# A change to a kernel

A Trainium2 kernel in raw Bass. Each change is traced through the code before it is run; then its result is given, and at the end why.

## The inputs

From the reference program:

~~~python
kernel_name = 'mk_gnn_resnorm_d2_gnn_r8_2f79fb'
~~~

The reference program's inputs, by name, type and shape:

~~~text
x: float32 [6250, 96]
src: int32 [106250]
dst: int32 [106250]
edge_attr_96: float32 [106250, 96]
L0_gnn_W_pre: float32 [96, 96]
L0_gnn_b_pre: float32 [96]
L0_gnn_W1: float32 [96, 96]
L0_gnn_b1: float32 [96]
L0_gnn_W2: float32 [96, 96]
L0_gnn_b2: float32 [96]
L1_gnn_W_lin: float32 [96, 96]
L1_gnn_b_lin: float32 [96]
L1_gnn_W_root: float32 [96, 96]
L1_gnn_b_root: float32 [96]
~~~

## The kernel

This version passes the check below. Parts that the changes do not touch are left out, as marked.

~~~python
from contextlib import ExitStack
import concourse.bass as bass
from concourse import mybir
F32 = mybir.dt.float32
BF16 = mybir.dt.bfloat16
I32 = mybir.dt.int32
ALU = mybir.AluOpType
ACT = mybir.ActivationFunctionType
AX = mybir.AxisListType
P = 128
N_NODES, D = 6250, 96
N_EDGES = 106250
EPS = 1e-5
UT = 5
GU = 3
BODY_TILES = N_EDGES // P
REM = N_EDGES - BODY_TILES * P
UNITS = BODY_TILES // UT
TAILS = [P] * (BODY_TILES - UNITS * UT) + [REM]
ALL_UNITS = UNITS + 1
COLS = BODY_TILES + 1
WIDE = 22
GROUPS = WIDE + UNITS - WIDE * GU
GT = GU * UT
WIDE_COLS = WIDE * GT
LAST_COL = (UNITS - 1) * UT
WIN = 128
NARROW = 64
WINDOWS = -(-N_NODES // WIN)
GS, ES, MS = 8, 4, 5
EARLY = 5
EARLY_TILES = EARLY * UT
ROWS_AT = 12
CT = 4
CN = CT * P
NT = -(-N_NODES // P)
NP = NT * P
REST = N_NODES - (NT - 1) * P
WHOLE = tuple(range(0, NT, CT)) + (NT,)
FINE = (0,) + tuple(range(3, NT - 5, CT)) + (NT - 4, NT - 2, NT)
CHUNKS = len(WHOLE) - 1
CUTS = len(FINE) - 1
BATCHES = -(-EARLY_TILES // CT)
XT_AT = (0, 1, 4, 8, CHUNKS)
PHASES = (16, 8)
RATE, RATE_LAST = 1.25, (1.5, 2, 3, 3, 5, 8)
TWO_FROM = 8
LATER = 2
AHEAD = 108
SOONER = 156
TOGETHER = ALL_UNITS - 3
ZS = 2
LAST_BACKS = 2
BY_VECTOR = 2
WD = 5
NW = N_NODES // WD
PAIRS = NW // 2
PK = -(-PAIRS // P)
WK = 2 * PK
KC = NT * WD
BP = 4
BUILDS = -(-PAIRS // BP)
GW = 25
GD = GW * WD
STORES = N_NODES // GD
DN = 2 * GD
SPANS = N_NODES // DN
PS = 8
SPLIT = 12
UPPER = N_NODES - SPLIT * DN
FLAG_AT = 1
BUILD_AT = 3
BUILD_STEP = 0.65
CREDIT = (11.0, 14.0)
LEAST = ((124, 8), (ALL_UNITS - 12, 4), (ALL_UNITS, 2))
SETS = (0, 5, 10, 15, 20, 25, 30, 35, 40, 45, 48, 50)
FINALS = len(SETS) - 1
ROWS = (slice(0, GD // 16 * 16), slice(GD // 16 * 16, GD))
EAGER = 5
EAGER_SPANS = SETS[EAGER] // 2
LOADED = (0, 1, 2, 3, 7, 4, 5, 6)
LOAD_AT, LOAD_STEP = 116, 4
assert REM > 0 and UT * D <= 512 and EARLY <= GS and NW * WD == N_NODES
assert NT % CT == 1 and len(TAILS) == 1 and SETS[-1] == STORES and STORES % 2 == 0 and STORES * GD == N_NODES
assert UNITS % 2 == 0
assert CUTS - 1 == next(c for c in range(CUTS) if FINE[c] == NT - 2) and FINE[CUTS - 2] == NT - 4
def needed(c):
    part = min(FINE[c + 1] * P, N_NODES) / N_NODES
    edges = N_EDGES * part + 4.4 * (N_EDGES * part * (1 - part)) ** 0.5 + 20
    units = min(-(-int(edges) // (P * UT)), UNITS)
    return GROUPS if c == CUTS - 1 else group_of(units - 1) + 1
def group_of(u):
    return min(u // GU if u < WIDE * GU else WIDE + u - WIDE * GU, GROUPS - 1)
def by_bank(u):
    return u % 2 == 0 and u < AHEAD
def reach(g):
    return WIN if g < WIDE else NARROW
def first_unit(g):
    return g * GU if g < WIDE else WIDE * GU + g - WIDE
def last_unit(g):
    return UNITS if g == GROUPS - 1 else first_unit(g + 1) - 1
def sizes(u):
    return [P] * UT if u < UNITS else TAILS
def tiles_of_cut(c):
    return FINE[c + 1] - FINE[c]
def last_pair_of(k):
    return (k * GW + GW - 1) // 2
def span_end(e):
    return DN * e + DN
def span_chunk(e):
    return next(c for c in range(CUTS) if FINE[c + 1] * P >= span_end(e))
def phases_of(c):
    return [p for p in range(PHASES[0]) if c < TWO_FROM or p not in (3, 14, 15)]
def schedule():
    order, pieces, runs = [], [], []
    added = [min(last_unit(g) + (LATER if last_unit(g) < SOONER else 1), ALL_UNITS) for g in range(GROUPS)]
    steps = {u: [] for u in range(ALL_UNITS)}
    at = 0
    for c in range(CUTS - 1):
        at = max(at, added[needed(c) - 1] + (needed(c) <= WIDE))
        rate = RATE if c < CUTS - 7 else RATE_LAST[c - (CUTS - 7)]
        phases = phases_of(c)
        for i, p in enumerate(phases):
            steps[min(at + int(i / rate), UNITS)].append((p, c))
        at = at + int((len(phases) - 1) / rate) + 1
    known, summed, apart = 0, [0] * SPANS, [None] * SPANS
    stored = [ALL_UNITS] * STORES
    built = BUILD_AT + int((BUILDS - 1) * BUILD_STEP)
    open_run, waiting, credit = [], [], 0.0
    def upto(e):
        return min(known, CUTS - 2 if e < EAGER_SPANS else CUTS - 1)
    def begin(e):
        to = upto(e)
        is_apart = span_chunk(e) >= known
        takes = None if is_apart else apart[e]
        apart[e] = len(runs) if is_apart else None
        runs.append([e, None, is_apart, takes])
        return [(e, c, len(runs) - 1, c == summed[e], c == to - 1) for c in range(summed[e], to)]
    def emit_piece(u):
        e, c, r, first, last = open_run.pop(0)
        order.append(("piece", len(pieces)))
        pieces.append((e, c, r, first, last))
        runs[r][1] = len(pieces) - 1
        summed[e] = c + 1
        if last:
            waiting.append((u, r))
    def pick(u, least):
        best, most = None, least - 1
        for e in range(SPANS):
            ready = span_chunk(e) < known or e >= SPLIT
            if ready and stored[2 * e + 1] + 4 <= u:
                gain = FINE[upto(e)] - FINE[summed[e]]
                if gain > most:
                    best, most = e, gain
        return best
    def flush(u):
        while waiting and waiting[0][0] < u:
            order.append(("dense", waiting.pop(0)[1]))
    def next_piece(u, least):
        if not open_run:
            e = pick(u, least)
            if e is not None:
                while len(waiting) > 2:
                    order.append(("dense", waiting.pop(0)[1]))
                open_run.extend(begin(e))
        if open_run:
            emit_piece(min(u, UNITS))
    order += [("meta", 0), ("edges", 0)]
    for u in range(ALL_UNITS):
        if u < AHEAD:
            order += [("add", g) for g in range(WIDE, GROUPS) if added[g] == u]
            order.append(("unit", u))
        else:
            order.append(("sums", u))
        if u >= ALL_UNITS - GS:
            order.append(("back", u - (ALL_UNITS - GS)))
        if u == FLAG_AT:
            order.append(("flag", 0))
        order += [("add", g) for g in range(WIDE) if added[g] == u]
        flush(u)
        order += [("store", k) for k in range(STORES) if stored[k] == u]
        if u >= LOAD_AT and (u - LOAD_AT) % LOAD_STEP == 0 and (u - LOAD_AT) // LOAD_STEP < len(LOADED):
            order.append(("load", LOADED[(u - LOAD_AT) // LOAD_STEP]))
        credit += CREDIT[u > built]
        pairs = []
        for j in range(BUILDS):
            if BUILD_AT + int(j * BUILD_STEP) == u:
                order.append(("build", j))
                pairs += range(j * BP, min(j * BP + BP, PAIRS))
        slots = max(len(pairs), 2 * CT)
        for i in range(slots):
            for k, (p, c) in enumerate(steps[u]):
                if k * slots // len(steps[u]) == i:
                    order.append(("step0", p, c))
                    if p == phases_of(c)[-1]:
                        known = c + 1
            if i == 2 and u < UNITS and by_bank(u + 1):
                order.append(("edges", u + 1))
            if AHEAD <= u + 1 < ALL_UNITS:
                if i == 2:
                    order += [("add", g) for g in range(WIDE, GROUPS) if added[g] == u + 1]
                if i == 3 and u <= TOGETHER:
                    order.append(("hot", u + 1))
                elif i == 5 and u < TOGETHER:
                    order.append(("product", u + 1))
                elif i == 4 and u == TOGETHER:
                    order += [("product", u + 1), ("hot", u + 2), ("product", u + 2)]
            if i < len(pairs):
                order.append(("pair", pairs[i]))
                for k in range(STORES):
                    if last_pair_of(k) == pairs[i]:
                        stored[k] = u + 1
            if credit >= CT:
                was = len(pieces)
                if open_run or not (waiting and u <= built + 1):
                    next_piece(u, next(n for until, n in LEAST if u < until))
                if len(pieces) > was:
                    credit -= tiles_of_cut(pieces[-1][1])
                else:
                    credit = min(credit, 2.0 * CT)
    order += [("add", g) for g in range(GROUPS) if added[g] == ALL_UNITS]
    order += [("load", c) for c in range(FINALS) if c not in LOADED]
    order += [("back", c) for c in range(GS, FINALS - LAST_BACKS)]
    while open_run or pick(2 * ALL_UNITS, 1) is not None:
        next_piece(2 * ALL_UNITS, 1)
    flush(2 * ALL_UNITS)
    def step1(c, *ps):
        order.extend(("step1", p, c) for p in ps)
    step1(0, 0)
    behind = {5: ((1, 0), (0, 1), (1, 1)), 12: ((0, 2), (1, 2))}
    for p in phases_of(CUTS - 1):
        order.append(("step0", p, CUTS - 1))
        order.extend(("step1",) + step for step in behind.get(p, ()))
    order += [("back", c) for c in range(FINALS - LAST_BACKS, FINALS)]
    turned, done = ([x[2] for x in order if x[0:2] == ("step1", p)] for p in (0, 1))
    for c in range(FINALS + 2):
        if c < FINALS:
            if c not in turned:
                step1(c, 0)
            if c < EAGER and c not in done:
                step1(c, 1)
            step1(c, 2, 3)
# ... lines 243 to 247 left out
def build(nc, x, xT_in, src, dst, first, tile_first, tile_rows, edge, edge_tail, W_pre, b_pre, W1, b1, W2, b2,
          WlinT, b_lin, WrootT, b_root, out):
    with ExitStack() as ctx:
        def sb(name, shape, dt=F32):
            return ctx.enter_context(nc.sbuf_tensor(name, shape, dt))
        def sem(name):
            return ctx.enter_context(nc.semaphore(name))
        def sems(name):
            return [sem(name + "_r0"), sem(name + "_r1")]
        table = [nc.dram_tensor("table_h", (NP, D), F32).ap(),
                 nc.dram_tensor("table_t", (NP, D), F32).ap()]
        x2_hbm = nc.dram_tensor("x2_hbm", (NP, D), F32).ap()
        counts_hbm = nc.dram_tensor("counts_hbm", (STORES, P, NT * GD), BF16).ap()
# ... lines 261 to 273 left out
        def hot_b(j):
            return hots[:, j % 2, 0:BP * P * 2].rearrange("p (i b w) -> p i b w", i=BP, w=2)
        def hot_k(j):
            return hots[:, j % 2, BP * P * 2:].rearrange("p (i k w) -> p i k w", i=BP, w=2)
        def scratch(raw, q, dt=F32):
            return raw[:, q * WK * P:(q + 1) * WK * P].bitcast(dt).rearrange("p (k e) -> p k e", e=P)
# ... lines 280 to 284 left out
        valid, key = scratch(piece_raw, 0), scratch(piece_raw, 2)
        sumT = sb("sumT", [D + 1, NP + WIN])
        kb = sb("kb", [P, 2 * WK * P], BF16)
        srcs = sb("srcs", [P, COLS], I32)
# ... lines 289 to 292 left out
        ident = sb("ident", [P, P])
        iota = sb("iota", [P, 256])
        thr = sb("thr", [P, WK])
        tiles_below = sb("tiles_below", [P, PK])
# ... lines 297 to 304 left out
        gath = sb("gath", [P, GS * UT, D])
        edg = sb("edg", [P, ES, UT, D])
        msg = sb("msg", [P, MS, UT, D + 1])
        onehot = sb("onehot", [P, MS, UT, WIN])
        rooms = {c: room for room, sets in ((counts_raw[:], (0, 1, 2, 3, 7)), (hots_raw[:], (4, 5, 6)),
                                            (edg[:].rearrange("p s j d -> p (s j d)"), (8, 9, 10)))
                 for c in sets}
        taken_up = {}
        last_counts = []
        for c in range(FINALS):
# ... lines 315 to 317 left out
            taken_up[id(rooms[c])] = at + words
            last_counts.append(rooms[c][:, at:at + words].bitcast(BF16))
        colsT = sb("colsT", [D + 1, CN])
        xTc = sb("xTc", [D + 1, CN])
# ... lines 322 to 329 left out
        bns = sb("bns", [P, FINALS + 1, UT, 6])
        mean = sb("mean", [P, FINALS + 1, UT])
        gap = sb("gap", [P, FINALS + 1, UT])
        gap_sq = sb("gap_sq", [P, FINALS + 1, UT])
        spread = sb("spread", [P, FINALS + 1, UT])
        inv = sb("inv", [P, FINALS + 1, UT])
        shift = sb("shift", [P, FINALS + 1, UT])
        degs = sb("degs", [P, CT])
        by_degs = sb("by_degs", [P, CT])
        by_spread = sb("by_spread", [P, CT])
        eps_degs = sb("eps_degs", [P, FINALS + 1, UT])
        slot_idx = sb("slot_idx", [P, UT], I32)
        dst_f = sb("dst_f", [P, UT])
        extent = sb("extent", [P, 8])
        worst = sb("worst", [1, 4])
        flag = sb("flag", [1, 1], I32)
        def bank(name, shape):
            return ctx.enter_context(nc.psum_tensor(name, shape, F32))
        seg, seg_odd = bank("seg", [P, 512]), bank("seg_odd", [P, 512])
        edges_ps = bank("edges_ps", [P, 512])
        bank_a, bank_b = (bank(f"bank_{q}", [P, 512]) for q in "ab")
        bank_q = [bank(f"bank_q{q}", [P, 512]) for q in range(2)]
        counters = bank("counters", [P, 512])
        iota_ps = counters[:, 0:WIN]
        iota_b = counters[:, WIN:WIN + P].bitcast(BF16).rearrange("p (b w) -> p b w", w=2)
        iota_k = counters[:, WIN + P:WIN + P + KC].bitcast(BF16).rearrange("p (k w) -> p k w", w=2)
        s_pad = sem("s_pad")
        s_ones = sem("s_ones")
        s_init = sem("s_init")
        s_twice = sem("s_twice")
        s_identz = sem("s_identz")
        s_const = sem("s_const")
        s_zero = sem("s_zero")
        s_base = sem("s_base")
        s_xT = [sem(f"s_xT{q}") for q in range(4)]
        s_wpre = sem("s_wpre")
        s_src_early = sem("s_src_early")
# ... lines 367 to 374 left out
        s_turned = sem("s_turned")
        s_kb = sem("s_kb")
        s_hots = sem("s_hots")
        s_pair = sem("s_pair")
        s_kept = sem("s_kept")
# ... lines 380 to 395 left out
        s_gath = [sem(f"s_gath{s}") for s in range(GS)]
        s_edge = [sem(f"s_edge{s}") for s in range(ES)]
        s_msg = sem("s_msg")
        s_eps = sem("s_eps")
        s_oh = sem("s_oh")
        s_seg = sem("s_seg")
        s_add = sem("s_add")
# ... lines 403 to 441 left out
        s_mean = sems("s_mean")
        s_sum = sem("s_sum")
        s_mean_v = sem("s_mean_v")
        s_var = sems("s_var")
        s_sqrt = sems("s_sqrt")
        s_inv = sems("s_inv")
        order, pieces, runs, apart = schedule()
        def before(item, *of):
            return sum(1 for x in order[:order.index(item)] if x[0:len(of)] == of)
        def added_before(item):
            return before(item, "add")
        def sums_at(u):
            return order.index(("sums", u) if u >= AHEAD else ("unit", u))
        def rooted_before(item):
            return sum(1 for x in order[:order.index(item)] if x[0] == "step0" and x[1] == phases_of(x[2])[-1])
        last_pair = order.index(("pair", PAIRS - 1))
        one_bank = sum(1 for r in range(len(runs)) if any(
            x[2] == r and order.index(("piece", q)) < last_pair for q, x in enumerate(pieces)))
        last_copied = max(u for u in range(UNITS) if by_bank(u))
        two_banks = sum(1 for r in range(len(runs)) if any(
            x[2] == r and order.index(("piece", q)) < sums_at(last_copied + 1) for q, x in enumerate(pieces)))
        def bank_of(r):
            if r < one_bank:
                return 1
            return (r - one_bank) % 2 if r < two_banks else (r - two_banks) % 3
        def sums(r):
            return (bank_q[0], bank_q[1], edges_ps)[bank_of(r)]
        def run_before(r):
            return max((v for v in range(r) if bank_of(v) == bank_of(r)), default=None)
        def set_nodes(c):
            return slice(SETS[c] * GD, SETS[c + 1] * GD)
        def chunks_of(c):
            return sum(1 for f in range(CUTS) if FINE[f] * P < set_nodes(c).stop)
        def is_apart(k):
            return apart[k // 2] is not None
        def tiles_in(c, cuts=FINE):
            return cuts[c + 1] - cuts[c]
        def again_0(step):
            for c in range(CUTS):
                for p in phases_of(c):
                    step(p, CUTS + c, c)
        def again_1(step):
            for c in range(FINALS):
                for p in range(PHASES[1]):
                    step(p, FINALS + c, c)
        def out_before(n, c):
            each = 16 * len(ROWS)
            return each * (n // FINALS * len(range(c % ZS, FINALS, ZS)) + c // ZS)
        def back_count(n):
            return 16 * (n // FINALS + 1)
        def x_count(n):
            return 32 * (n + 1) + 16 * ((n + 1) // CUTS)
        def nodes_of(c, cuts=FINE):
            return slice(cuts[c] * P, cuts[c + 1] * P)
        def tiles_of(c, cuts=FINE):
            return slice(cuts[c], cuts[c + 1])
        def flat(a):
            return a.rearrange("p t d -> p (t d)")
        def rows_of(tab, c, cuts=FINE):
            return tab[nodes_of(c, cuts), :].rearrange("(t p) d -> p t d", p=P)
        def by_tile(bank, tiles, d=D):
            return bank[:, 0:tiles * d].rearrange("p (t d) -> p t d", d=d)
        def place_of(c):
            return (ALL_UNITS + c) % GS
        def back(c):
            if c >= GS:
                return msg[0:GD, c - GS, 0:tiles_in(c, SETS), 0:D]
            return gath[0:GD, place_of(c) * UT:place_of(c) * UT + tiles_in(c, SETS)]
        def by_rows(tab, c):
            return tab[set_nodes(c), :].rearrange("(t p) d -> p t d", p=GD)
        def by_vector(c):
            return c >= FINALS - BY_VECTOR
        def of_its_kind(n, c):
            return n // FINALS * BY_VECTOR + c - (FINALS - BY_VECTOR) if by_vector(c) else \
                n // FINALS * (FINALS - BY_VECTOR) + c
        def set_bank(c):
            return (bank_q[0], bank_q[1], edges_ps, seg, seg_odd, bank_a, bank_b)[c % 7]
        def group_sum(g):
            return (seg, seg_odd)[g % 2][0:D + 1, 0:reach(g)]
        def turned_set(c):
            return set_bank(c)[0:GD, 0:tiles_in(c, SETS) * (D + 1)].rearrange("p (t d) -> p t d", d=D + 1)
        def per_node(v, tiles):
            return v.unsqueeze(2).to_broadcast([P, tiles, D])
        def gathers_before(u):
            return sum(16 * len(sizes(v)) for v in range(EARLY, u + 1) if v % GS == u % GS)
        def edges_landed(u):
            return sum(16 * (1 if v < UNITS else len(TAILS)) for v in range(u + 1) if v % ES == u % ES)
        def batch(b):
            return range(b * CT, min((b + 1) * CT, EARLY_TILES))
        def second_bank(c):
            return bank_b if c >= TWO_FROM else bank_a
        def pair_bank(m):
            return (bank_q[0], bank_b)[m % 2]
        def pairs_in(j):
            return min(BP, PAIRS - j * BP)
        def slot_tiles(u):
            s = u % GS
            return slice(s * UT, s * UT + len(sizes(u)))
        def left_flag(eng):
            eng.wait_ge(s_flag, 1)
            reg = eng.alloc_register("left_flag")
            eng.reg_load(reg, flag[0:1, 0:1])
            return reg
        block = ctx.enter_context(nc.Block())
        @block.sync
        def _(sp):
# ... lines 548 to 552 left out
            sp.dma_start(dsts[:, 0:COLS - 1], dst[0]).then_inc(s_dst, 16)
            sp.dma_start(base[:], first.partition_broadcast(P)).then_inc(s_dst, 16)
            sp.dma_start(dsts[0:REM, COLS - 1:COLS], dst[1]).then_inc(s_dst, 16)
            sp.dma_start(srcs[:, EARLY_TILES:COLS - 1], src[0][:, EARLY_TILES:]).then_inc(s_src, 16)
            sp.dma_start(srcs[0:REM, COLS - 1:COLS], src[1]).then_inc(s_src, 16)
            def load_edges(u):
                s = u % ES
                if u < UNITS:
                    sp.dma_start(edg[:, s].rearrange("p j d -> p (j d)"),
                                 edge[u * P:(u + 1) * P, :]).then_inc(s_edge[s], 16)
                else:
                    for j, k in enumerate(TAILS):
                        sp.dma_start(edg[0:k, s, j, :], edge_tail[j * P:j * P + k, :]
                                     ).then_inc(s_edge[s], 16)
            def load_x(n, c):
                if n > 0:
                    sp.wait_ge(s_zx, n)
                whole = tiles_in(c) - (c == CUTS - 1)
                sp.dma_start(xc[:, 0:whole], x[FINE[c] * P:(FINE[c] + whole) * P, :].rearrange("(t p) d -> p t d", p=P)
                             ).then_inc(s_xc, 16)
                cols = min(tiles_in(c) * P, N_NODES - FINE[c] * P)
                sp.dma_start(xTc[0:D, 0:cols], xT_in[:, FINE[c] * P:FINE[c] * P + cols]).then_inc(s_xc, 16)
                if c == CUTS - 1:
                    sp.dma_start(xc[0:REST, whole], x[N_NODES - REST:N_NODES, :]).then_inc(s_xc, 16)
            for u in range(ES):
                load_edges(u)
            for c in range(CHUNKS):
# ... lines 580 to 590 left out
            def store_counts(k):
                sp.wait_ge(s_kept, last_pair_of(k) + 1)
                sp.dma_start(counts_hbm[k], counts[:, k % 2].rearrange("p a n -> p (a n)")
                             ).then_inc(s_store[k % 2], 16)
            def load_piece(q):
                e, c = pieces[q][:2]
                for s in range(2):
                    sp.wait_ge(s_store[s], 16 * (e + 1))
                if q >= PS:
                    sp.wait_ge(s_used, q - PS + 1)
                cols = slice(FINE[c] * GD, FINE[c + 1] * GD)
                sp.dma_start(piece[:, q % PS, :, 0:tiles_in(c) * GD],
                             counts_hbm[2 * e:2 * e + 2, :, cols].rearrange("h b n -> b h n")
                             ).then_inc(s_piece[q % PS], 16)
            def load_last(c):
# ... lines 606 to 612 left out
                else:
                    sp.wait_ge(s_msg, ALL_UNITS)
                cols = slice(FINE[CUTS - 2 if c < EAGER else CUTS - 1] * GD, NT * GD)
                sp.dma_start(last_counts[c].rearrange("p (h n) -> p h n", n=cols.stop - cols.start),
                             counts_hbm[SETS[c]:SETS[c + 1], :, cols].rearrange("h b n -> b h n")
                             ).then_inc(s_load[c], 16)
            def load_back(n, c):
                sp.wait_ge(s_xr, 16 * (n // FINALS * CUTS + chunks_of(c)))
                if c >= GS and n < FINALS:
                    sp.wait_ge(s_seg, GROUPS)
                elif n < FINALS:
                    sp.wait_ge(s_msg, ALL_UNITS - GS + c + 1)
                else:
                    sp.wait_ge(s_ladd[1], ALL_UNITS * WINDOWS + 1)
                sp.dma_start(back(c), by_rows(x2_hbm, c)).then_inc(s_back[c], 16)
            def step_0(p, n, c):
                tiles = tiles_in(c)
                if p == 0 and n >= CUTS:
                    load_x(n, c)
                if p == 6 and n < CUTS - 1:
                    load_x(n + 1, c + 1)
                if p == 11:
                    sp.wait_ge(s_x2, n + 1)
                    sp.dma_start(rows_of(x2_hbm, c), xr[:, 0:tiles, 0:D]).then_inc(s_xr, 16)
                if p == 13 and n >= CUTS:
                    sp.wait_ge(s_t, n + 1)
                    sp.dma_start(rows_of(table[1], c), z[:, 1, 0:tiles]).then_inc(s_shipped, 16)
            def step_1(p, n, c):
                if p == 0 and n >= FINALS:
                    load_back(n, c)
                if p == 7 and c < FINALS - 1:
                    sp.wait_ge(s_y, n + 1)
                    if by_vector(c):
                        sp.wait_ge(s_y_rest, of_its_kind(n, c) + 1)
                    else:
                        sp.wait_ge(s_y_pool, of_its_kind(n, c) + 1)
                    rows = by_rows(out, c)
                    for part in ROWS:
                        sp.dma_start(rows[part], back(c)[part]).then_inc(s_out[c % ZS], 16)
            stores_sent, loaded, ahead = 0, 0, PS
            for item in order:
                what = item[0]
                if what in ("unit", "product"):
                    if item[1] + ES < ALL_UNITS:
                        sp.wait_ge(s_msg, item[1] + 1)
                        load_edges(item[1] + ES)
                elif what == "store":
# ... lines 660 to 693 left out
        def _(pool):
# ... lines 695 to 720 left out
            for u in range(EARLY, ALL_UNITS):
                if u >= GS:
                    pool.wait_ge(s_msg, u - GS + 1)
                for j, k in enumerate(sizes(u)):
                    t = u * UT + j
# ... lines 726 to 745 left out
            def last_tile(n, c):
                t = tiles_in(c, SETS) - 1
                row = back(c)[:, t, :]
                pool.wait_ge(s_shift, n + 1)
                pool.tensor_scalar(row, row, inv[0:GD, c + 1, t:t + 1], shift[0:GD, c + 1, t:t + 1],
                                   ALU.mult, ALU.add).then_inc(s_y_pool, 1)
            def final_by_pool(n):
                for c in range(FINALS - BY_VECTOR + 2):
                    if c < FINALS - BY_VECTOR:
                        mean_and_var(n + c, c)
                    if c >= 2:
                        last_tile(n + c - 2, c - 2)
# ... lines 758 to 779 left out
        def _(act):
# ... lines 781 to 791 left out
            for b in range(BATCHES + 1):
                if b < BATCHES:
                    act.wait_ge(s_xrows_turned, b + 1)
                    cols = slice(0, len(batch(b)) * P)
                    act.copy((x2T, y1)[b % 2][0:D, cols], bank_a[0:D, cols]).then_inc(s_xrows_kept, 1)
                if b > 0:
                    c = CHUNKS + b - 1
# ... lines 799 to 803 left out
            def keep_windows():
                for q in range(5):
                    act.wait_ge(s_turned, q + 1)
                    turned = (bank_q[0], bank_q[1], edges_ps, bank_a, bank_b)[q][:]
                    act.copy(kb[:, q * 512:(q + 1) * 512].rearrange("e (k p w) -> e k w p", k=2, w=2),
                             turned.rearrange("e (k w p) -> e k w p", k=2, w=2)).then_inc(s_kb, 1)
            def keep_pair(m):
                counted = pair_bank(m)[:, 0:2 * KC].rearrange("p (w a n) -> p a w n", w=2, n=WD)
                (k, i), (k_last, _) = divmod(2 * m, GW), divmod(2 * m + 1, GW)
                act.wait_ge(s_pair, m + 1)
                if (i == 0 or k_last != k) and k_last >= 2:
                    act.wait_ge(s_store[k_last % 2], 16 * (k_last // 2))
                if k_last == k:
                    act.copy(counts[:, k % 2, :, i * WD:(i + 2) * WD].rearrange("p a (w n) -> p a w n", w=2), counted
                             ).then_inc(s_kept, 1)
                else:
                    act.copy(counts[:, k % 2, :, i * WD:], counted[:, :, 0])
                    act.copy(counts[:, k_last % 2, :, 0:WD], counted[:, :, 1]).then_inc(s_kept, 1)
            def step_0(p, n, c):
                tiles = tiles_in(c)
# ... lines 824 to 840 left out
                if p == 11:
                    act.wait_ge(s_x2t, n + 1)
                    if n > 0:
                        act.wait_ge(s_rmm, n)
                    act.copy(x2T[:, 0:tiles * P], second_bank(c)[0:D + 1, 0:tiles * P]).then_inc(s_x2T, 1)
            def step_1(p, n, c):
                s, tiles = c + 1, tiles_in(c, SETS)
                if p == 4:
                    if by_vector(c):
                        act.wait_ge(s_mean_v, of_its_kind(n, c) * 3 + 3)
                    else:
                        act.wait_ge(s_var[1], of_its_kind(n, c) + 1)
                    act.activation(inv[0:GD, s, 0:tiles], spread[0:GD, s, 0:tiles], ACT.Sqrt, scale=1.0 / D
                                   ).then_inc(s_sqrt[1], 1)
                if p == 6:
                    act.wait_ge(s_shift, n + 1)
                    for t in range((tiles + 1) // 2 if by_vector(c) else tiles - 1):
                        last = act.activation(back(c)[:, t, :], back(c)[:, t, :], ACT.Identity,
                                              bias=shift[0:GD, s, t:t + 1], scale=inv[0:GD, s, t:t + 1])
                    last.then_inc(s_y, 1)
                if p == 7 and c == FINALS - 1:
                    act.wait_ge(s_y, n + 1)
                    act.wait_ge(s_y_rest, of_its_kind(n, c) + 1)
                    rows = by_rows(out, c)
                    for part in ROWS:
                        act.dma_start(rows[part], back(c)[part]).then_inc(s_out[c % ZS], 16)
            def copy_edges(u):
                if u > 0:
                    act.wait_ge(s_msg, u - 1)
                else:
                    act.wait_ge(s_kb, 3)
                act.wait_ge(s_edge[u % ES], edges_landed(u))
                if u < UNITS:
                    act.copy(edges_ps[:, 0:UT * D], edg[:, u % ES].rearrange("p j d -> p (j d)")).then_inc(s_eps, 1)
                else:
                    for j, k in enumerate(TAILS):
                        last = act.copy(edges_ps[0:k, j * D:(j + 1) * D], edg[0:k, u % ES, j, :])
                    last.then_inc(s_eps, 1)
            act.wait_ge(s_w, 8 * 16)
            for item in order:
                what = item[0]
                if what == "edges":
                    copy_edges(item[1])
                elif what == "meta":
                    keep_windows()
                elif what == "pair":
                    keep_pair(item[1])
                elif what == "step0":
                    step_0(item[1], item[2], item[2])
                elif what == "step1":
                    step_1(item[1], item[2], item[2])
            flag_reg = left_flag(act)
            with act.If_ne(flag_reg, 0):
                for r in range(2):
                    with act.Fori(0, UNITS) as g:
                        act.wait_ge(s_ladd[r], g * WINDOWS + 1)
                        act.copy(slot_idx[:], srcs[:, bass.ds(g * UT, UT)]).then_inc(s_lidx[r], 1)
                    act.wait_ge(s_ladd[r], UNITS * WINDOWS + 1)
                    act.copy(slot_idx[:, 0:len(TAILS)], srcs[:, UNITS * UT:COLS]).then_inc(s_lidx[r], 1)
                    (again_0, again_1)[r]((step_0, step_1)[r])
        def general_dve(dve, r, rows):
# ... lines 902 to 907 left out
            def general_unit(g, ks):
# ... lines 909 to 911 left out
                if r == 0:
                    dve.wait_ge(s_lgath[0], g * (16 * UT) + 16 * tiles)
                    dve.wait_ge(s_ledge, g * 16 + 16 * (tiles if ks is TAILS else 1))
                    if ks is TAILS:
                        for j, rows_j in enumerate(ks):
                            last = dve.tensor_tensor(msg[0:rows_j, 0, j, 0:D], gath[0:rows_j, j, :],
                                                     edg[0:rows_j, 0, j, :], ALU.mult)
                        last.then_inc(s_lmsg, 1)
                    else:
                        dve.tensor_tensor(msg[:, 0, 0:tiles, 0:D], gath[:, 0:tiles],
                                          edg[:, 0, 0:tiles], ALU.mult).then_inc(s_lmsg, 1)
                with dve.Fori(0, WINDOWS) as w:
                    dve.wait_ge(s_ldst[r], g + 1)
                    dve.wait_ge(s_ladd[r], g * WINDOWS + w + 1)
                    dve.tensor_scalar(rel[:, 0:tiles], dst_f[:, 0:tiles],
                                      win_start[:, bass.ds(w, 1)], None, ALU.subtract
                                      ).then_inc(s_lrel[r], 1)
                    dve.wait_ge(s_lrel[r], g * WINDOWS + w + 1)
                    dve.tensor_tensor(
                        onehot[:, 0, 0:tiles],
                        iota_ps[:].unsqueeze(1).to_broadcast([P, tiles, WIN]),
                        rel[:, 0:tiles].unsqueeze(2).to_broadcast([P, tiles, WIN]),
                        ALU.is_equal).then_inc(s_loh[r], 1)
                    dve.wait_ge(s_lseg[r], g * WINDOWS + w + 1)
                    dve.tensor_tensor(sumT[0:rows, bass.ds(w * WIN, WIN)],
                                      sumT[0:rows, bass.ds(w * WIN, WIN)],
                                      seg[0:rows, 0:WIN], ALU.add).then_inc(s_ladd[r], 1)
            with dve.Fori(0, UNITS) as g:
                general_unit(g, sizes(0))
            general_unit(UNITS, TAILS)
            dve.wait_ge(s_ladd[r], ALL_UNITS * WINDOWS + 1)
        def node_stage_0(dve, p, n, c):
            tiles = tiles_in(c)
            rows, mean_0, spread_0 = z[:, 0, 0:tiles], mean[:, 0, 0:tiles], spread[:, 0, 0:tiles]
            if p == 0:
                if n < CUTS:
                    dve.wait_ge(s_add, needed(c))
                dve.wait_ge(s_xc, x_count(n))
                if n > 0:
# ... lines 951 to 953 left out
            if p == 4:
                dve.wait_ge(s_x1n, n + 1)
                if n == 0:
                    for q in range(4):
                        dve.wait_ge(s_tab[q], 16 * len(range(q, CHUNKS, 4)))
                turned = by_tile(second_bank(c), tiles, D + 1)
                dve.tensor_scalar(degs[:, 0:tiles], turned[:, :, D], -1.0, 1.0, ALU.add, ALU.max)
                dve.tensor_tensor(rows, xc[:, 0:tiles], turned[:, :, 0:D], ALU.add).then_inc(s_zx, 1)
            if p == 7:
# ... lines 963 to 992 left out
            if p == 13:
# ... lines 994 to 998 left out
                if n > CUTS:
                    dve.wait_ge(s_shipped, 16 * (n - CUTS))
                dve.tensor_tensor(t, by_tile(bank_a, tiles), by_node, ALU.mult)
                dve.tensor_tensor(high, by_tile(bank_a, tiles), by_node, ALU.mult).then_inc(s_t, 1)
                dve.wait_ge(s_t, n + 1)
                dve.tensor_tensor(rest, t, high, ALU.subtract)
# ... lines 1005 to 1056 left out
        def _(dve):
# ... lines 1058 to 1067 left out
            dve.wait_ge(s_const, 1)
            dve.tensor_copy(iota_ps, iota[:, 0:WIN])
            twice = piece_raw[:, 0:P + KC]
            twice_bf = twice.bitcast(BF16).rearrange("p (k w) -> p k w", w=2)
            dve.tensor_copy(twice_bf[:, 0:P], iota[:, 0:P].unsqueeze(2).to_broadcast([P, P, 2]))
            dve.tensor_copy(twice_bf[:, P:], iota[:, 1:1 + KC].unsqueeze(2).to_broadcast([P, KC, 2])
                            ).then_inc(s_twice, 1)
            dve.wait_ge(s_twice, 1)
            dve.tensor_copy(counters[:, WIN:WIN + P + KC], twice).then_inc(s_init, 1)
            dve.wait_ge(s_first, 16)
            for k in range(PK):
# ... lines 1079 to 1081 left out
            dve.wait_ge(s_below, 1)
            dve.tensor_scalar(widx[:], tiles_below[:], -1.0, 0.0, ALU.add, ALU.max).then_inc(s_widx, 1)
            taken_at = [0] + [needed(c) for c in range(CUTS)]
            for c in range(CUTS):
# ... lines 1086 to 1091 left out
            dve.tensor_tensor(
                rel[:, 0:WIDE_COLS].rearrange("p (g j) -> p g j", j=GT),
                dsts[:, 0:WIDE_COLS].rearrange("p (g j) -> p g j", j=GT),
                base[:, 0:WIDE].unsqueeze(2).to_broadcast([P, WIDE, GT]),
                ALU.subtract)
            dve.tensor_tensor(
                rel[:, WIDE_COLS:COLS - 1].rearrange("p (g j) -> p g j", j=UT),
                dsts[:, WIDE_COLS:COLS - 1].rearrange("p (g j) -> p g j", j=UT),
                base[:, WIDE:GROUPS].unsqueeze(2).to_broadcast([P, GROUPS - WIDE, UT]),
                ALU.subtract)
            dve.tensor_tensor(rel[0:REM, COLS - 1:COLS], dsts[0:REM, COLS - 1:COLS],
                              base[0:REM, GROUPS - 1:GROUPS], ALU.subtract)
            dve.tensor_tensor(taken[:], taken[:], base[:], ALU.subtract).then_inc(s_rel, 1)
            dve.wait_ge(s_rel, 2)
            dve.tensor_reduce(extent[:, 0:1], rel[:, 0:WIDE_COLS], AX.X, ALU.max)
            dve.tensor_reduce(extent[:, 6:7], rel[:, WIDE_COLS:COLS], AX.X, ALU.max)
            dve.tensor_reduce(extent[:, 1:2], rel[:], AX.X, ALU.min)
            dve.tensor_reduce(extent[:, 5:6], taken[:], AX.X, ALU.max).then_inc(s_ext, 1)
            dve.wait_ge(s_ext, 1)
            dve.tensor_scalar(extent[:, 7:8], extent[:, 6:7], float(WIN - NARROW), None, ALU.add)
            dve.tensor_scalar(extent[:, 4:5], extent[:, 1:2], -1.0, None, ALU.mult).then_inc(s_ext, 1)
            dve.wait_ge(s_ext, 2)
            dve.tensor_tensor(extent[:, 0:1], extent[:, 0:1], extent[:, 7:8], ALU.max).then_inc(s_ext, 1)
            dve.wait_ge(s_ext, 3)
            dve.tensor_scalar(extent[:, 3:4], extent[:, 0:1], -float(WIN - 1), None, ALU.add).then_inc(s_ext, 1)
            dve.wait_ge(s_zero, 1)
            dve.wait_ge(s_init, 1)
            def hot(u):
                s = u % MS
                if u >= MS:
                    dve.wait_ge(s_seg, group_of(u - MS) + 1)
                w = reach(group_of(u))
                if u < UNITS:
                    dve.tensor_tensor(
                        onehot[:, s, :, 0:w], iota_ps[:, 0:w].unsqueeze(1).to_broadcast([P, UT, w]),
                        rel[:, u * UT:(u + 1) * UT].unsqueeze(2).to_broadcast([P, UT, w]),
                        ALU.is_equal).then_inc(s_oh, 1)
                else:
                    for j, k in enumerate(TAILS):
                        t = u * UT + j
                        last = dve.tensor_tensor(onehot[0:k, s, j, 0:w], iota_ps[0:k, 0:w],
                                                 rel[0:k, t:t + 1].to_broadcast([k, w]), ALU.is_equal)
                    last.then_inc(s_oh, 1)
            def multiply(u):
                s = u % MS
                if by_bank(u):
                    dve.wait_ge(s_eps, u // 2 + 1)
                    edges = by_tile(edges_ps, UT)
                else:
                    dve.wait_ge(s_edge[u % ES], edges_landed(u))
                    edges = edg[:, u % ES]
                if u < EARLY:
                    dve.wait_ge(s_h, CHUNKS - (-(u + 1) * UT // CT))
                else:
                    dve.wait_ge(s_gath[u % GS], gathers_before(u))
                if u < UNITS:
                    dve.tensor_tensor(
                        msg[:, s, :, 0:D], gath[:, slot_tiles(u), :], edges, ALU.mult).then_inc(s_msg, 1)
                else:
                    for j, k in enumerate(TAILS):
                        last = dve.tensor_tensor(msg[0:k, s, j, 0:D], gath[0:k, u % GS * UT + j, :],
                                                 edges[0:k, j, :], ALU.mult)
                    last.then_inc(s_msg, 1)
            def add(g):
                b = dve.value_load(base[0:1, g:g + 1], min_val=0, max_val=N_NODES - 1)
                dve.wait_ge(s_seg, g + 1)
                if g > 0:
                    dve.wait_ge(s_add, g)
                if before(("add", g), "dense") > 0:
# ... lines 1161 to 1163 left out
                if rooted_before(("add", g)) > 0:
                    dve.wait_ge(s_base, rooted_before(("add", g)))
                w = reach(g)
                dve.tensor_tensor(sumT[:, bass.ds(b, w)], sumT[:, bass.ds(b, w)],
                                  group_sum(g), ALU.add).then_inc(s_add, 1)
            def merge_windows():
                in_order = iter(range(1, 20))
                def wait():
                    dve.wait_ge(s_merge, next(in_order))
                def by_pair(t):
                    return t.rearrange("p (k w) e -> p k w e", w=2)
                def twice_each(t):
                    return t.unsqueeze(2).to_broadcast([P, PK, 2, P])
                def second(t):
                    return by_pair(t)[:, :, 1]
                dst_a, src_a, dst_b, src_b_rows, dst_c, src_c = (wrow[:, :, q, :] for q in range(6))
                starts = thr[:].unsqueeze(2).to_broadcast([P, WK, P])
                dve.wait_ge(s_wrow, 16 * PK)
                dve.tensor_tensor(by_pair(sel), twice_each(dst_a), by_pair(starts), ALU.is_lt)
# ... lines 1183 to 1212 left out
            def judge():
                dve.wait_ge(s_extT, 1)
                dve.tensor_reduce(worst[:, 0:1], bank_a[0:1, 0:3 * P], AX.X, ALU.max)
                dve.tensor_reduce(worst[:, 1:2], bank_a[0:1, 3 * P:4 * P], AX.X, ALU.add).then_inc(s_ext, 1)
                dve.wait_ge(s_ext, 5)
                dve.tensor_scalar(worst[:, 2:3], worst[:, 1:2], -1.0, float(N_EDGES), ALU.mult, ALU.add
                                  ).then_inc(s_ext, 1)
                dve.wait_ge(s_ext, 6)
                dve.tensor_tensor(worst[:, 3:4], worst[:, 0:1], worst[:, 2:3], ALU.max).then_inc(s_ext, 1)
                dve.wait_ge(s_ext, 7)
                dve.tensor_scalar(flag[:], worst[:, 3:4], 0.0, None, ALU.is_gt).then_inc(s_flag, 1)
            def build_hots(j):
                n, w = pairs_in(j), j * BP * 2
                keys, blocks = (kb[:, q * WK * P + w:q * WK * P + w + 2 * n].rearrange("p (i w) -> p i w", w=2)
                                for q in range(2))
                if j == 0:
                    dve.wait_ge(s_kb, 5)
                if j >= 2:
                    dve.wait_ge(s_pair, (j - 1) * BP)
                dve.tensor_tensor(hot_b(j)[:, 0:n], iota_b.unsqueeze(1).to_broadcast([P, n, P, 2]),
                                  blocks.unsqueeze(2).to_broadcast([P, n, P, 2]), ALU.is_equal)
                dve.tensor_tensor(hot_k(j)[:, 0:n], iota_k.unsqueeze(1).to_broadcast([P, n, KC, 2]),
                                  keys.unsqueeze(2).to_broadcast([P, n, KC, 2]), ALU.is_equal).then_inc(s_hots, 1)
            def dense(r):
                e, q, is_apart, takes = runs[r]
# ... lines 1238 to 1248 left out
                if takes is not None:
                    dve.tensor_tensor(total, total, high, ALU.add).then_inc(s_taken, 1)
                    dve.wait_ge(s_taken, sum(1 for v in runs[:r + 1] if v[3] is not None))
                dve.wait_ge(s_used, q + 1)
                if is_apart and not any(v[0] == e and v[2] for v in runs[:r]):
# ... lines 1254 to 1279 left out
                    def step_again(p, n, c, r=r):
                        (node_stage_0, node_stage_1)[r](dve, p, n, c)
# ... lines 1282 to 1284 left out
        def _(pe):
            pe.wait_ge(s_wpre, 32)
            def hold(semaphore, value):
                pe.wait_ge(semaphore, value)
                pe.ldweights(w_pre[:].bitcast(BF16)[:, 0:P])
            parts_known = [0]
            def hold_parts(c):
                if c + 1 > parts_known[0]:
                    hold(s_parts, c + 1)
                    parts_known[0] = c + 1
            def product(bank, left_T, w, tiles):
                for t in range(tiles):
                    last = pe.matmul(bank[:, t * D:(t + 1) * D], left_T[:, t * P:(t + 1) * P], w[:],
                                     start=True, stop=True)
                return last
# ... lines 1300 to 1325 left out
            def unit(u):
                g = group_of(u)
                if u == first_unit(g) and g >= 2 and order.index(("add", g - 2)) > sums_at(u):
                    hold(s_add, g - 1)
                pe.wait_ge(s_msg, u + 1)
                n = len(sizes(u))
                for j, k in enumerate(sizes(u)):
# ... lines 1333 to 1352 left out
            def count_pair(m):
                j, i = m // BP, m % BP
                if i == 0:
                    hold(s_hots, j + 1)
                if m < 2:
                    pe.wait_ge(s_kb, (1, 5)[m])
                else:
                    pe.wait_ge(s_kept, m - 1)
                for w in range(2):
                    last = pe.matmul(pair_bank(m)[:, w * KC:(w + 1) * KC], hot_b(j)[:, i, :, w], hot_k(j)[:, i, :, w],
                                     start=True, stop=True)
                last.then_inc(s_pair, 1)
            def begin_run(r):
                if run_before(r) is not None:
                    hold(s_dense, run_before(r) + 1)
                elif bank_of(r) == 2:
                    hold(s_msg, last_copied + 1)
                elif bank_of(r) == 1:
                    hold(s_kb, 2)
                else:
                    hold(s_kept, PAIRS)
# ... lines 1374 to 1425 left out
            def turn_set(n, c):
# ... lines 1427 to 1430 left out
                else:
                    pe.wait_ge(s_ladd[1], ALL_UNITS * WINDOWS + 1)
                if c >= 7:
                    hold(s_f, n - 6)
# ... lines 1435 to 1465 left out
            def step_1(p, n, c):
                if p == 0:
                    last = turn_set(n, c)
                    if n >= FINALS:
                        last.then_inc(s_aggn, 1)
                if p == 1 and n < FINALS:
                    add_counts(c, CUTS - 2)
                if p == 2 and n < FINALS:
                    add_counts(c, CUTS - 1).then_inc(s_aggn, 1)
# ... lines 1475 to 1510 left out
def kernel(**inputs):
# ... lines 1512 to 1515 left out
    def edge_columns(e):
        body = e[:BODY_TILES * P].reshape(BODY_TILES, P).T
        return body, e[BODY_TILES * P:].reshape(REM, 1)
    def padded_tiles(e, fill):
        return np.concatenate([e, np.full((COLS + 2) * P - N_EDGES, fill, e.dtype)]).reshape(COLS + 2, P)
# ... lines 1521 to 1527 left out
        "first": a["dst"][[first_unit(g) * UT * P for g in range(GROUPS)]], "tile_first": a["dst"][::P],
# ... lines 1529 to 1538 left out
    d = {k: nc.dram_tensor(f"in_{k}", v.shape, mybir.dt.from_np(v.dtype), kind="ExternalInput").ap()
         for k, v in arrays.items()}
    out = nc.dram_tensor("out_y", (N_NODES, D), F32, kind="ExternalOutput").ap()
    build(nc, d["x"], d["xT"], (d["src_body"], d["src_tail"]), (d["dst_body"], d["dst_tail"]),
          d["first"], d["tile_first"], d["tile_rows"], d["edge"], d["edge_tail"], d["W_pre"], d["b_pre"],
# ... lines 1544 to 1548 left out
~~~

## The check

Each version is built for the chip and then run in the instruction-level simulator with its race detector on. The run must end, and the outputs must be finite and agree with the reference within bounds. A version can fail by a data race, a semaphore race, a deadlock, NaN or inf, wrong values, a read of memory that it has not written, or a refusal by the build. The simulator fills memory that was never written with NaN and refuses most reads of bytes that still belong to an earlier tile.

## Change 1, to the kernel above

~~~diff
--- before.py
+++ after.py
@@ -91,8 +91,6 @@
     return GROUPS if c == CUTS - 1 else group_of(units - 1) + 1
 def group_of(u):
     return min(u // GU if u < WIDE * GU else WIDE + u - WIDE * GU, GROUPS - 1)
-def by_bank(u):
-    return u % 2 == 0 and u < AHEAD
 def reach(g):
     return WIN if g < WIDE else NARROW
 def first_unit(g):
@@ -194,8 +192,10 @@
                     order.append(("step0", p, c))
                     if p == phases_of(c)[-1]:
                         known = c + 1
-            if i == 2 and u < UNITS and by_bank(u + 1):
+            if i == 2 and u <= TOGETHER:
                 order.append(("edges", u + 1))
+                if u == TOGETHER:
+                    order.append(("edges", u + 2))
             if AHEAD <= u + 1 < ALL_UNITS:
                 if i == 2:
                     order += [("add", g) for g in range(WIDE, GROUPS) if added[g] == u + 1]
@@ -457,7 +457,7 @@
         last_pair = order.index(("pair", PAIRS - 1))
         one_bank = sum(1 for r in range(len(runs)) if any(
             x[2] == r and order.index(("piece", q)) < last_pair for q, x in enumerate(pieces)))
-        last_copied = max(u for u in range(UNITS) if by_bank(u))
+        last_copied = AHEAD - 1
         two_banks = sum(1 for r in range(len(runs)) if any(
             x[2] == r and order.index(("piece", q)) < sums_at(last_copied + 1) for q, x in enumerate(pieces)))
         def bank_of(r):
@@ -516,6 +516,10 @@
                 n // FINALS * (FINALS - BY_VECTOR) + c
         def set_bank(c):
             return (bank_q[0], bank_q[1], edges_ps, seg, seg_odd, bank_a, bank_b)[c % 7]
+        def edges_of(u):
+            return (edges_ps if u < AHEAD else counters)[:, 0:UT * D]
+        def iota_of(u):
+            return iota_ps if u < AHEAD else iota
         def group_sum(g):
             return (seg, seg_odd)[g % 2][0:D + 1, 0:reach(g)]
         def turned_set(c):
@@ -865,16 +869,19 @@
                     for part in ROWS:
                         act.dma_start(rows[part], back(c)[part]).then_inc(s_out[c % ZS], 16)
             def copy_edges(u):
-                if u > 0:
-                    act.wait_ge(s_msg, u - 1)
+                if u == 0:
+                    act.wait_ge(s_kb, 3)
+                elif u == AHEAD:
+                    act.wait_ge(s_hots, BUILDS)
+                    act.wait_ge(s_oh, AHEAD)
                 else:
-                    act.wait_ge(s_kb, 3)
+                    act.wait_ge(s_msg, u)
                 act.wait_ge(s_edge[u % ES], edges_landed(u))
                 if u < UNITS:
-                    act.copy(edges_ps[:, 0:UT * D], edg[:, u % ES].rearrange("p j d -> p (j d)")).then_inc(s_eps, 1)
+                    act.copy(edges_of(u), edg[:, u % ES].rearrange("p j d -> p (j d)")).then_inc(s_eps, 1)
                 else:
                     for j, k in enumerate(TAILS):
-                        last = act.copy(edges_ps[0:k, j * D:(j + 1) * D], edg[0:k, u % ES, j, :])
+                        last = act.copy(edges_of(u)[0:k, j * D:(j + 1) * D], edg[0:k, u % ES, j, :])
                     last.then_inc(s_eps, 1)
             act.wait_ge(s_w, 8 * 16)
             for item in order:
@@ -929,7 +936,7 @@
                     dve.wait_ge(s_lrel[r], g * WINDOWS + w + 1)
                     dve.tensor_tensor(
                         onehot[:, 0, 0:tiles],
-                        iota_ps[:].unsqueeze(1).to_broadcast([P, tiles, WIN]),
+                        iota[:, 0:WIN].unsqueeze(1).to_broadcast([P, tiles, WIN]),
                         rel[:, 0:tiles].unsqueeze(2).to_broadcast([P, tiles, WIN]),
                         ALU.is_equal).then_inc(s_loh[r], 1)
                     dve.wait_ge(s_lseg[r], g * WINDOWS + w + 1)
@@ -1123,23 +1130,19 @@
                 w = reach(group_of(u))
                 if u < UNITS:
                     dve.tensor_tensor(
-                        onehot[:, s, :, 0:w], iota_ps[:, 0:w].unsqueeze(1).to_broadcast([P, UT, w]),
+                        onehot[:, s, :, 0:w], iota_of(u)[:, 0:w].unsqueeze(1).to_broadcast([P, UT, w]),
                         rel[:, u * UT:(u + 1) * UT].unsqueeze(2).to_broadcast([P, UT, w]),
                         ALU.is_equal).then_inc(s_oh, 1)
                 else:
                     for j, k in enumerate(TAILS):
                         t = u * UT + j
-                        last = dve.tensor_tensor(onehot[0:k, s, j, 0:w], iota_ps[0:k, 0:w],
+                        last = dve.tensor_tensor(onehot[0:k, s, j, 0:w], iota_of(u)[0:k, 0:w],
                                                  rel[0:k, t:t + 1].to_broadcast([k, w]), ALU.is_equal)
                     last.then_inc(s_oh, 1)
             def multiply(u):
                 s = u % MS
-                if by_bank(u):
-                    dve.wait_ge(s_eps, u // 2 + 1)
-                    edges = by_tile(edges_ps, UT)
-                else:
-                    dve.wait_ge(s_edge[u % ES], edges_landed(u))
-                    edges = edg[:, u % ES]
+                dve.wait_ge(s_eps, u + 1)
+                edges = by_tile(edges_of(u), UT)
                 if u < EARLY:
                     dve.wait_ge(s_h, CHUNKS - (-(u + 1) * UT // CT))
                 else:
~~~

### Trace

1. The diff, hunk by hunk.
 - `by_bank` is removed.
 - `schedule`: `("edges", u + 1)` is emitted for every `u <= TOGETHER`, and `("edges", u + 2)` too at `TOGETHER`.
 - `last_copied = AHEAD - 1` moves `two_banks`, hence `bank_of` and `begin_run`.
 - New `edges_of` (edges_ps, then counters) and `iota_of` (PSUM iota_ps, then SBUF iota).
 - `copy_edges`: new waits on s_kb, s_hots, s_oh, s_msg; new targets.
 - `general_dve`: iota_ps becomes `iota[:, 0:WIN]`.
 - `hot`: iota_of. `multiply`: waits s_eps `u + 1`, always reads PSUM.

2. Constants: BODY_TILES = 830, REM = 10, UNITS = 166, one tail, ALL_UNITS = 167, AHEAD = 108, TOGETHER = 164. PAIRS = 625, BUILDS = 157, KC = 245. FINE is 0,3,7,…,43,45,47,49, so CUTS = 14.

3. Is each unit copied once? `("edges", 0)` comes at the start of the order, right after `("meta", 0)`. `slots >= 8`, so `i == 2` always occurs; u = 0..164 gives 1..165, and u = 164 adds 166. That is 167 items, each with one s_eps increment (the tail only on `last`). `multiply(u)` waits `u + 1`: 1 for u=0, 109 for u=108, 167 for u=166. Counts agree.

4. The edges_ps write after read. Copy 0 waits `s_kb` 3, after ACT's own copy of the window bank out of edges_ps. Copy 1 waits `s_msg` 1, so multiply(0) has read the bank; copy 107 waits 107. One engine holds the bank at a time: copy u, s_eps, multiply u, s_msg, copy u+1. No collision between ACT and VectorE there.

5. The first write to counters, copy 108. The bank holds iota_ps in columns 0:128, iota_b in 128:256, iota_k in 256:501; `edges_of` overwrites 0:480. Who still reads them? `build_hots` reads iota_b and iota_k; `s_hots` reaching BUILDS = 157 means the last has finished. `hot(0..107)` reads iota_ps; `act.wait_ge(s_oh, AHEAD)` needs 108 increments, one per hot, so hot(107) is done. `hot(108)` onward takes `iota`. The general path now also reads `iota[:, 0:WIN]`. ScalarE and VectorE in one bank and quadrant at once would raise a collision, as the Trainium skill's PSUM page says; these two waits exclude it. Whether left-out `merge_windows` lines read counters is not visible, but they belong to the "meta" stage, before hot(107).

6. Can copy 108 hang? It sits in iteration 107 at `i == 2`. The last build is at 3 + int(156*0.65) = 104, and unit 107 comes in iteration 107 ahead of its slots. Both awaited events are earlier in the order. `hot(108)` at `i == 3` does not count towards the 108. Closed.

7. Copies 109..166 wait `s_msg >= u`, so multiply(u-1) has left counters. Example u = 130: edges 130 is at iteration 129, `i == 2`; it waits s_msg 130, product 129, emitted in iteration 128 at `i == 5`. Product 130 follows at iteration 129, `i == 5`. Backward-pointing, no cycle.

8. The exception is u = 164. ACT gets edges 165 and 166 back to back, while product 165 comes at `i == 4`. Copy 166 waits s_msg 166, which is product 165, later in the order. Does VectorE need any ACT item behind edges 166 before product 165? ACT only serves edges, meta, pair, step0 and step1. Pairs ended at 104.
 For step0, the last scheduled cut is c = 12: `needed(12)` uses 6016/6250 of the edges, about 102,564, hence 161 units, group 116, added at 161. Cut 11 starts at 155 and leaves `at` = 158, so cut 12 starts at 161. Its 13 phases at rate 8 fall at 161 and 162. `steps[164]` is empty.
 VectorE has in between only adds (group ending at unit 164, whose sums need product 164), hot 165 (needs group_of(160) summed) and possibly dense. None printed waits for ACT's later items. Copy 165 needs s_msg 165, not 166, product 165 then needs s_eps 166, and copy 166 follows. Closed.

9. Edge slots. `load_edges(u + 4)` follows `s_msg >= u + 1`; multiply(u) itself waited for copy u's s_eps, so ACT has finished reading `edg[:, u % ES]`. Load 166 is issued at product 162, before copy 166 needs it. The late rooms in edg wait `s_msg` ALL_UNITS, which covers the last copy. VectorE no longer waits on s_edge, but it no longer reads edg on this path either.

10. The run banks. `last_copied` = 107, so `sums_at(108)` finds `("sums", 108)`. Runs with a piece before it use bank_q[0]/bank_q[1]; the first run on edges_ps holds `s_msg` 108, after multiply(107), the last reader of edges_ps. No race.

11. Could moving `two_banks` create a deadlock? A run started in iteration 107 now may hold dense(r-2), which, if that run ended in 107, flushes in iteration 108. Cut 6 occupies 95..107, so `steps[107]` is only phase 15 at slot 0, ahead of that slot's piece. VectorE then meets adds for unit 106, hot 108 and product 108; their PE, ACT and pool inputs are earlier. It reaches the flush.

12. At the switch, the first three-bank run uses bank 0 and the previous run may too, if the two-bank count is odd. It then holds dense(r-1), flushed an iteration later. Cut 7 starts at 108 with rate 1.5: phases 0 and 1 at 108, phase 2 at 109, phases 3 and 4 at 110. Among printed VectorE phases only 0 and 4 fall here; phase 0 precedes any piece of 108. A straddling run holds at most 27 tiles at 14 tiles per iteration, so it ends by 109. The dense is reached without PE's later phases, as far as the printed lines show; parts of `dense` and of the stages are left out.

13. Legality and shape. `act.copy(edges_of(u), ...)` writes fp32 [128, 480] within one 512-column bank, from SBUF. `multiply` takes one PSUM input (edges) and one SBUF (gath); the Trainium skill's PSUM limit is one such tensor input. `hot` with iota takes two SBUF inputs, both at partition 0, so the mismatched-quadrant hang does not apply. `iota` is [P, 256] fp32, written before `s_const` and read for iota_ps, so columns 0:128 hold the same values. The tail reads counters[0:10, 0:96], exactly what copy 166 wrote.

14. No fault was found. The riskiest access is copy 108 into counters, closed by `act.wait_ge(s_hots, BUILDS)` and `act.wait_ge(s_oh, AHEAD)`; next is edges 166 ahead of product 165, closed by the empty `steps[164]`. Remaining doubt lies in left-out lines that might still read counters or constrain dense. A pass is expected.

Verdict before the run: it passes the check (chance of passing: 84 in 100).

### Result

The version passed the check. It also gave the right result on a Trainium2 chip.

## Why change 1 passed

A near version failed with a data race:

~~~text
PsumBankConflict: PSUM bank conflict (core 0): PE WRITE(segs) and the earlier Activation WRITE(segs) both use PSUM bank 0, partitions 0-31, and nothing orders them: the earlier instruction is Activation instruction #37 and engine PE is only synchronized with Activation instructions through #36.
Prior Instruction I-5219 : ACT TensorCopy wait:S[s_edge1]>=16 out=[dt.float32@segs_set+272:[[1024, 128], [1, 480]]] in=[dt.float32@edg_set+480:[[1920, 128], [1, 480]]]  update:S[s_eps]++1
[cut]
~~~

From that version to this one (the hunks that bear on the fault; 4 others are left out):

~~~diff
--- before.py
+++ after.py
@@ -92,6 +92,4 @@
 def group_of(u):
     return min(u // GU if u < WIDE * GU else WIDE + u - WIDE * GU, GROUPS - 1)
-def in_segs(u):
-    return u % 2 == 1 or u >= AHEAD
 def reach(g):
     return WIN if g < WIDE else NARROW
@@ -348,6 +346,5 @@
         def bank(name, shape):
             return ctx.enter_context(nc.psum_tensor(name, shape, F32))
-        segs = bank("segs", [P, 2 * 512])
-        seg, seg_odd = segs[:, 0:512], segs[:, 512:]
+        seg, seg_odd = bank("seg", [P, 512]), bank("seg_odd", [P, 512])
         edges_ps = bank("edges_ps", [P, 512])
         bank_a, bank_b = (bank(f"bank_{q}", [P, 512]) for q in "ab")
@@ -520,9 +517,10 @@
         def set_bank(c):
             return (bank_q[0], bank_q[1], edges_ps, seg, seg_odd, bank_a, bank_b)[c % 7]
+        def edges_of(u):
+            return (edges_ps if u < AHEAD else counters)[:, 0:UT * D]
+        def iota_of(u):
+            return iota_ps if u < AHEAD else iota
         def group_sum(g):
-            return (seg[0:D + 1, 0:reach(g)], seg_odd[0:D + 1, 512 - reach(g):512])[g % 2]
-        def edges_of(u):
-            first = 512 - UT * D // 2
-            return segs[:, first:first + UT * D] if in_segs(u) else edges_ps[:, 0:UT * D]
+            return (seg, seg_odd)[g % 2][0:D + 1, 0:reach(g)]
         def turned_set(c):
             return set_bank(c)[0:GD, 0:tiles_in(c, SETS) * (D + 1)].rearrange("p (t d) -> p t d", d=D + 1)
@@ -872,9 +870,11 @@
                         act.dma_start(rows[part], back(c)[part]).then_inc(s_out[c % ZS], 16)
             def copy_edges(u):
-                shared = [v for v in range(u) if in_segs(v) == in_segs(u)]
-                if shared:
-                    act.wait_ge(s_msg, shared[-1] + 1)
-                elif u == 0:
+                if u == 0:
                     act.wait_ge(s_kb, 3)
+                elif u == AHEAD:
+                    act.wait_ge(s_hots, BUILDS)
+                    act.wait_ge(s_oh, AHEAD)
+                else:
+                    act.wait_ge(s_msg, u)
                 act.wait_ge(s_edge[u % ES], edges_landed(u))
                 if u < UNITS:
~~~

The deciding rule is on the Trainium skill's PSUM page: two engines must be ordered per bank and quadrant, not per address. The easiest place to break it is the bank that `copy_edges` writes.

Here `edges_of` gives `edges_ps` for u < 108 and `counters` afterwards. `act.wait_ge(s_msg, u)` puts copy u behind multiply(u-1). At u = 108, `act.wait_ge(s_hots, BUILDS)` and `act.wait_ge(s_oh, AHEAD)` put it behind the last VectorE reads of the iota copies. PE's runs take `edges_ps` only after `hold(s_msg, last_copied + 1)`, which is 108; its earlier use for the windows is closed by `s_kb` 3. No printed PE line writes `counters`.

The near version copied odd units into `segs` from column 512 - 240 = 272, so 240 columns lay in each of PE's sum banks. The copy that the message prints waits `s_edge1` >= 16 and writes at +272: unit 1. With `shared` empty, it had no other wait. PE's unit 0 waits `s_msg` 1, which through `s_eps` covers only copy 0, likely #36; #37 is left unordered. The PE write is likely unit 0's sum. Its columns, 0:128 at most, are disjoint from 272:512, which does not help. Separate `seg` and `seg_odd`, never given to `edges_of`, remove that pair.

The trace in hindsight. The forecast was right. Steps 4, 5 and 10 decided it: one engine at a time in `edges_ps`, the two waits before copy 108, and `s_msg` 108 before PE takes the bank.

Step 1 is wrong to list the `s_kb` wait as new: copy 0 already had `act.wait_ge(s_kb, 3)`, and the diff only moves it. Step 8 has one false figure: "6016/6250 of the edges, about 102,564". That share is 102,272; 102,564 includes the margin of `needed`. The 161 units, the start at 161 and the empty `steps[164]` still hold.

Step 5 on `merge_windows` and step 12 on `dense` and the stages rested on left-out lines. The pass settles in the simulator that neither races nor deadlocks; the chip run gave the right result. Whether PE ever writes `counters` was not asked; no printed line does.

To carry over. When a copy by one engine moves to another PSUM bank, list every engine that uses that bank and quadrant, disjoint columns included, and find the wait that orders the first copy as well as the later ones.
